# A change to a kernel

A Trainium2 kernel in Tile for eight cores. Each change is traced through the code before it is run; then its result is given, and at the end why.

## The inputs

From the reference program:

~~~python
kernel_name = 'mk_macaron_d1_jaxref_r8_d34b66'
~~~

The reference program's inputs, by name, type and shape, before any split over the cores:

~~~text
L0_attn_hidden_states: bfloat16 [1, 2048, 512]
L0_attn_Wq: bfloat16 [4096, 512]
L0_attn_Wk: bfloat16 [1024, 512]
L0_attn_Wv: bfloat16 [1024, 512]
L0_attn_Wo: bfloat16 [512, 4096]
L0_attn_Wg: bfloat16 [4096, 512]
L0_attn_Win: bfloat16 [32, 512]
L0_attn_dt_bias: bfloat16 [32]
L0_attn_A_log_bias: bfloat16 [32]
L0_attn_gnorm_w: bfloat16 [128]
L0_ffn_router_weight: bfloat16 [64, 512]
L0_ffn_router_bias: bfloat16 [64]
L0_ffn_expert_bias: bfloat16 [64, 512]
~~~

## The kernel

This version passes the check below.

~~~python
import numpy as np
import ml_dtypes
import concourse.bass as bass
import concourse.tile as tile
from concourse import mybir
BF = mybir.dt.bfloat16
F32 = mybir.dt.float32
ACT = mybir.ActivationFunctionType
ALU = mybir.AluOpType
PSUM = bass.MemoryType.PSUM
DRAM = bass.MemoryType.DRAM
GROUPS = [list(range(8))]
CORES = ("core_a", "core_b", "hbm")
P = 128
HID = 512
L = 2048
NCH = 16
NH = 4
def input_shard_spec():
    return {
        "L0_attn_Wq": (CORES, None),
        "L0_attn_Wk": (CORES, None),
        "L0_attn_Wv": (CORES, None),
        "L0_attn_Wg": (CORES, None),
        "L0_attn_Win": (CORES, None),
        "L0_attn_dt_bias": (CORES,),
        "L0_attn_A_log_bias": (CORES,),
        "L0_attn_Wo": (None, CORES),
    }
def _tables():
    inv = 1.0 / 10000.0 ** (np.arange(0, P, 2, dtype=np.float32) / P)
    ang = np.arange(L, dtype=np.float32)[None, :] * inv.astype(np.float32)[:, None]
    cos = np.concatenate([np.cos(ang), np.cos(ang)], 0)
    sin = np.concatenate([-np.sin(ang), np.sin(ang)], 0)
    idx = np.arange(P)
    b16 = lambda a: np.ascontiguousarray(a.astype(ml_dtypes.bfloat16))
    sel = np.zeros((P, 8, P), np.float32)
    for n in range(8):
        for s in range(8):
            for t in range(16):
                sel[s * 16 + t, n, n * 16 + t] = 1.0
    return dict(
        cs=b16(np.stack([cos, sin], 1)),
        ident=b16(np.eye(P)),
        ident32=np.eye(P, dtype=np.float32),
        ones=b16(np.full((P, P), 1.0 / P)),
        sel=b16(sel),
        tri=(idx[:, None] <= idx[None, :]).astype(np.float32),
        one32=np.ones((P, P), np.float32),
        mask=np.where(idx[None, :] >= idx[:, None], 0.0, -1e30).astype(np.float32),
    )
def kernel(tc: tile.TileContext, ins: dict, outs: list) -> None:
    from contextlib import ExitStack
    nc = tc.nc
    out = outs[0]
    x_d = ins["L0_attn_hidden_states"]
    with ExitStack() as es:
        const = es.enter_context(tc.tile_pool(name="const", bufs=1))
        big = es.enter_context(tc.tile_pool(name="big", bufs=1))
        work = es.enter_context(tc.tile_pool(name="work", bufs=2))
        small = es.enter_context(tc.tile_pool(name="small", bufs=4))
        psum = es.enter_context(tc.tile_pool(name="psum", bufs=1, space=PSUM))
        dram = es.enter_context(tc.tile_pool(name="dram", bufs=1, space=DRAM))
        def pst(tag, bufs, shape=(P, 512), dt=F32):
            return psum.tile(list(shape), dt, name="ps_" + tag, tag=tag, bufs=bufs)
        ET = mybir.EngineType
        es.enter_context(
            tc.manual_schedule(engines={ET.Activation, ET.PE, ET.DVE, ET.Pool, ET.SP})
        )
        nc.scalar.preload_act_table_set("natural_log_exp_and_others")
        pid = nc.sync.partition_id()
        xv = x_d.rearrange("o (a n r t) h -> (o r) a n t h", a=2, n=8, r=8, t=16)
        xb = []
        for a in range(2):
            t = big.tile([P, HID], BF, name=f"xb{a}", tag="vw", bufs=7)
            nc.sync.dma_start(
                out=t[:],
                in_=xv[bass.ds(pid, 1), a].rearrange("o n t h -> (o n) t h"),
            )
            xb.append(t)
        tab = _tables()
        def load_const(name, dt, q):
            arr = tab[name]
            d = nc.inline_tensor(arr, name=f"c_{name}")
            t = const.tile(list(arr.shape), dt, name=name)
            q.dma_start(out=t[:], in_=d[:])
            return t
        def load_in(name, shape, src, q=nc.sync):
            t = const.tile(shape, BF, name=name)
            q.dma_start(out=t[:], in_=src)
            return t
        def load_w(key, rows):
            nt = rows // P
            tag = {"Wq": "ktok", "Wg": "vtok", "Wo": "gate", "Wv": "vw", "Wk": "vw"}[key]
            t = big.tile([P, nt, HID], BF, name="raw_" + key, tag=tag, bufs={"gate": 4, "vw": 7}.get(tag, 1))
            nc.sync.dma_start(
                out=t[:], in_=ins["L0_attn_" + key].rearrange("(a p) h -> p a h", p=P)
            )
            return t
        ident = load_const("ident", BF, nc.gpsimd)
        rw = load_in("rw", [64, HID], ins["L0_ffn_router_weight"][:, :], nc.scalar)
        rbB = load_in("rbB", [P, 64], ins["L0_ffn_router_bias"][:].partition_broadcast(P))
        eb_raw = load_in("eb_raw", [64, HID], ins["L0_ffn_expert_bias"][:, :])
        eb = const.tile([64, HID], BF, name="eb")
        wv = load_w("Wv", 128)
        win = load_in("raw_Win", [NH, HID], ins["L0_attn_Win"][:, :])
        wk = load_w("Wk", 128)
        wq = load_w("Wq", 512)
        wg = load_w("Wg", 512)
        gw = load_in("gw", [P, 1], ins["L0_attn_gnorm_w"][:].unsqueeze(1))
        alog = load_in("alog", [P, NH], ins["L0_attn_A_log_bias"][:].partition_broadcast(P))
        dtb = load_in("dtb", [P, NH], ins["L0_attn_dt_bias"][:].partition_broadcast(P))
        wo = load_w("Wo", 512)
        tri = load_const("tri", F32, nc.gpsimd)
        one32 = load_const("one32", F32, nc.gpsimd)
        ident32 = load_const("ident32", F32, nc.gpsimd)
        ones = load_const("ones", BF, nc.gpsimd)
        mask = load_const("mask", F32, nc.gpsimd)
        nc.gpsimd.tensor_scalar(eb[:], eb_raw[:], 0.5, None, op0=ALU.mult)
        eps = const.tile([P, 1], F32, name="eps")
        nc.vector.memset(eps[:], 1e-5)
        sl = lambda i: slice(i * P, (i + 1) * P)
        rot = [0]
        def alt(shape=(P, 512), dt=F32):
            tags = [("y", 2), ("s", 1), ("c", 1), ("ss", 1), ("y", 2), ("o", 1)]
            t = tags[rot[0] % 6]
            rot[0] += 1
            return pst(t[0], t[1], shape, dt)
        rwT = const.tile([P, 4, 64], BF, name="rwT")
        rwT32 = const.tile([P, 4, 64], F32, name="rwT32")
        nws = const.tile([P, 64], F32, name="nws")
        id2 = const.tile([P, 64], BF, name="id2")
        neg1 = const.tile([P, P], BF, name="neg1")
        nc.vector.memset(neg1[:], -1.0)
        def w_r():
            pt = alt((P, 4, 64), BF)
            for kt in range(4):
                nc.tensor.transpose(pt[:, kt, :], rw[:, sl(kt)], ident[:64, :64])
            nc.scalar.copy(rwT[:], pt[:])
        def w_r2():
            pn = alt((P, 64))
            for kt in range(4):
                nc.tensor.matmul(
                    pn[:], neg1[:], rwT[:, kt, :], start=kt == 0, stop=kt == 3
                )
            nc.scalar.copy(nws[:], pn[:])
        def ln_stats(src, n=P):
            st = small.tile([P, 6], F32, name="st", tag="st")
            nc.vector.bn_stats(st[:n], src)
            mv = small.tile([P, 2], F32, name="mv", tag="mv")
            nc.vector.bn_aggr(mv[:n], st[:n])
            yield 0
            rs = small.tile([P, 1], F32, name="rs", tag="rs")
            nc.scalar.activation(rs[:n], mv[:n, 1:2], ACT.Ln, bias=eps[:n])
            nc.scalar.activation(rs[:n], rs[:n], ACT.Exp, scale=-0.5)
            return mv, rs
        def normed_T(src, mv, rs, dst, n=P):
            h = work.tile([P, HID], BF, name="h", tag="h")
            nc.vector.tensor_scalar(
                h[:n], src, mv[:n, 0:1], rs[:n], op0=ALU.subtract, op1=ALU.mult
            )
            yield 0
            p = pst("proj", 2, (P, 4, P), BF)
            for kt in range(4):
                nc.tensor.transpose(p[:, kt, :n], h[:n, sl(kt)], ident[:n, :n])
            nc.scalar.copy(
                dst.rearrange("p s k f -> p k s f"),
                p[:].rearrange("p k (s f) -> p k s f", s=2),
            )
        def ffn_steps(src, dst, n=P, ps=None, slow=False, pT=None, centre=False, xtag=None):
            lo = src.dtype == BF
            centre = centre or lo
            pj = ps or (lambda shape=(P, 512), dt=F32: pst("proj", 2, shape, dt))
            p = pT or (alt((P, 4, P), BF) if lo else pj((P, 4, P)))
            idt = ident if lo else ident32
            if pT is None:
                for kt in range(4):
                    nc.tensor.transpose(p[:, kt, :n], src[:, sl(kt)], idt[:n, :n])
            xT = work.tile([P, 4, P], BF if lo else F32, name="xT", tag="xT" if lo else "x2T", bufs=2 if lo else 1)
            nc.scalar.copy(xT[:, :, :n], p[:, :, :n])
            yield 0
            mv, rs = yield from ln_stats(src, n)
            if ps:
                ngm = small.tile([P, 1], F32, name="ngm", tag="ngm")
                nc.vector.tensor_scalar(ngm[:n], mv[:n, 0:1], -1.0, None, op0=ALU.mult)
                xc = work.tile([P, HID], F32, name="xc", tag="lt", bufs=1)
                nc.scalar.activation(xc[:n], src, ACT.Identity, bias=ngm[:n])
            elif centre and not lo:
                xc = work.tile([P, HID], F32, name="xc", tag="lt", bufs=1)
                nc.gpsimd.tensor_scalar(xc[:n], src, mv[:n, 0:1], None, op0=ALU.subtract)
            yield 0
            pl = (alt if lo else pj)((P, 64))
            wt = rwT if lo else rwT32
            for kt in range(4):
                nc.tensor.matmul(
                    pl[:n], xT[:, kt, :n], wt[:, kt, :], start=kt == 0, stop=kt == 3
                )
            yield 1
            lg = small.tile([P, 64], F32, name="lg", tag="lg", bufs=2)
            if lo:
                nc.vector.scalar_tensor_tensor(
                    lg[:n], nws[:n], mv[:n, 0:1], pl[:n], op0=ALU.mult, op1=ALU.add
                )
            nc.vector.scalar_tensor_tensor(
                lg[:n], lg[:n] if lo else pl[:n], rs[:n], rbB[:n], op0=ALU.mult, op1=ALU.add
            )
            m8 = small.tile([P, 8], F32, name="m8", tag="m8")
            nc.vector.max(m8[:n], lg[:n])
            nm = small.tile([P, 1], F32, name="nm", tag="nm")
            nc.vector.tensor_scalar(nm[:n], m8[:n, 0:1], -1.0, None, op0=ALU.mult)
            if slow:
                yield 0
            if lo:
                xc = work.tile([P, HID], F32, name="xc", tag=xtag, bufs=1)
                nc.vector.tensor_scalar(xc[:n], src, mv[:n, 0:1], None, op0=ALU.subtract)
            ex = small.tile([P, 64], F32, name="ex", tag="ex", bufs=2)
            z = small.tile([P, 1], F32, name="z", tag="z")
            nc.scalar.activation(ex[:n], lg[:n], ACT.Exp, bias=nm[:n], accum_out=z[:n])
            yield 1
            w = small.tile([P, 64], BF, name="w", tag="w")
            ws = small.tile([P, 1], F32, name="ws", tag="ws")
            nc.vector.scalar_tensor_tensor(
                w[:n], lg[:n], m8[:n, 7:8], ex[:n], op0=ALU.is_ge, op1=ALU.mult,
                accum_out=ws[:n],
            )
            if slow:
                yield 0
            pw = pj((64, P), BF)
            nc.tensor.transpose(pw[:, :n], w[:n], ident[:n, :n])
            s2 = small.tile([P, 1], F32, name="s2", tag="s2")
            nc.vector.reciprocal(s2[:n], z[:n])
            u = small.tile([P, 1], F32, name="u", tag="u")
            nc.vector.scalar_tensor_tensor(
                u[:n], ws[:n], s2[:n], rs[:n], op0=ALU.mult, op1=ALU.mult
            )
            yield 0
            wT = small.tile([64, P], BF, name="wT", tag="wT")
            nc.vector.tensor_copy(wT[:, :n], pw[:, :n])
            yield 0
            pm = pj()
            halves = (slice(0, 256), slice(256, HID)) if ps else (slice(0, HID),)
            for f in halves:
                nc.tensor.matmul(pm[:n, f], wT[:, :n], eb[:, f], start=True, stop=True)
            t = work.tile([P, HID], F32, name="t", tag="fft", bufs=2)
            if not (ps or centre):
                c = small.tile([P, 1], F32, name="c", tag="c")
                nc.vector.tensor_scalar(
                    c[:n], mv[:n, 0:1], u[:n], -0.5, op0=ALU.mult, op1=ALU.mult
                )
            nc.vector.tensor_scalar(u[:n], u[:n], 0.5, 1.0, op0=ALU.mult, op1=ALU.add)
            if not (ps or centre):
                nc.vector.tensor_scalar(
                    t[:n], src, u[:n], c[:n], op0=ALU.mult, op1=ALU.add
                )
            else:
                if ps:
                    yield 0
                f = halves[0]
                nc.vector.tensor_scalar(
                    t[:n, f], xc[:n, f], u[:n], mv[:n, 0:1], op0=ALU.mult, op1=ALU.add
                )
                for f in halves[1:]:
                    nc.scalar.activation(
                        t[:n, f], xc[:n, f], ACT.Identity, bias=mv[:n, 0:1], scale=u[:n]
                    )
            yield 1
            for f in halves:
                nc.vector.scalar_tensor_tensor(
                    dst[:, f], pm[:n, f], s2[:n], t[:n, f], op0=ALU.mult, op1=ALU.add
                )
        def exchange(cc, k, dst, src, pattern, repeat):
            kw = dict(repeat=pattern) if repeat else dict(rearrange=pattern)
            inc = cc.remote_dma_broadcast_einops(dst, src, remote_sem=cc.sems[k], **kw)
            cc.wait_inc(cc.sems[k], inc, acquire=[dst])
        evs = [big.tile([P, 2, 8, 4, 64], BF, name=f"ev{a}", tag=f"ev{a}") for a in range(2)]
        every = [big.tile([P, 4, 8, P], BF, name=f"hc{a}", tag=f"hc{a}") for a in range(2)]
        x1 = [big.tile([P, HID], F32, name=f"x1_{a}") for a in range(2)]
        cc1 = es.enter_context(ExitStack())
        ccg = cc1.enter_context(
            tc.collective(replica_groups=GROUPS, shared_outs=[e[:] for e in evs], sems=4)
        )
        def pre(a):
            t = x1[a]
            yield from ffn_steps(xb[a][:], t[:], xtag=("lt", "tmp")[a])
            mv, rs = yield from ln_stats(t[:])
            yield 1
            hn = work.tile([P, 2, 4, 64], BF, name="hn", tag="hn")
            yield from normed_T(t[:], mv, rs, hn[:])
            incs = [
                ccg.remote_dma_broadcast_einops(
                    evs[a][:, i],
                    hn[:, i],
                    remote_sem=ccg.sems[2 * a + i],
                    repeat="R p k f -> S p R k f",
                )
                for i in range(2)
            ]
            for i in range(2):
                ccg.wait_inc(ccg.sems[2 * a + i], incs[i], acquire=[evs[a][:, i]])
            yield 1
        def wT4(dst, srcs, scale=None):
            p = alt((P, 4, P), BF)
            for i, s in enumerate(srcs):
                nc.tensor.transpose(p[:, i, :], s, ident[:])
            if scale is None:
                nc.scalar.copy(dst, p[:])
            else:
                nc.scalar.activation(dst, p[:], ACT.Copy, scale=scale)
        wvT = const.tile([P, 4, 132], BF, name="wvT")
        wkT = const.tile([P, 4, P], BF, name="wkT")
        wgT = const.tile([P, NH, 4, P], BF, name="wgT")
        wqT = const.tile([P, NH, 4, P], BF, name="wqT")
        woT = const.tile([P, NH, HID], BF, name="woT")
        gw32 = const.tile([P, 1], F32, name="gw32")
        nA = const.tile([P, NH], F32, name="nA")
        def w_v():
            wT4(wvT[:, :, 0:P], [wv[:, 0, sl(k)] for k in range(4)])
            pw_ = alt((P, 4, NH), BF)
            for kt in range(4):
                nc.tensor.transpose(pw_[:, kt, :], win[:, sl(kt)], ident[:NH, :NH])
            nc.scalar.copy(wvT[:, :, P : P + NH], pw_[:])
        def w_k():
            wT4(wkT[:], [wk[:, 0, sl(k)] for k in range(4)])
        def w_g(h):
            wT4(wgT[:, h], [wg[:, h, sl(k)] for k in range(4)])
        def w_q(h):
            wT4(wqT[:, h], [wq[:, h, sl(k)] for k in range(4)])
        def w_o(h):
            wT4(
                woT[:, h, :].rearrange("p (a b) -> p a b", a=4),
                [wo[:, k, sl(h)] for k in range(4)],
                gw32[:],
            )
        def hcopy(a):
            for i in range(2):
                for kt in range(4):
                    nc.vector.tensor_copy(
                        every[a][:, kt, 4 * i : 4 * i + 4].rearrange(
                            "p n (r t) -> p n r t", r=8
                        ),
                        evs[a][:, i, :, kt, :].rearrange("p r (n t) -> p n r t", n=4),
                    )
        recv = [big.tile([P, 8, HID], BF, name=f"recv{a}") for a in range(2)]
        gate, qT, qe, vw, dec = {}, {}, {}, {}, {}
        ktok = big.tile([P, NCH, P], BF, name="ktok", tag="ktok")
        vtok = big.tile([P, NCH, P], BF, name="vtok", tag="vtok")
        bcol = big.tile([P, NCH, NH], F32, name="bcol")
        cdec = big.tile([P, NCH, NH], F32, name="cdec")
        wcol = big.tile([P, NCH, NH], F32, name="wcol")
        def grp(g, kt):
            return evs[g // 2][:, g % 2, :, kt, :].rearrange(
                "p r (n t) -> p n r t", n=4
            )
        zt = small.tile([P, NCH, NH], F32, name="zt", tag="zt", bufs=1)
        def v_dt(n2):
            p = alt((P, 2, 256))
            c0 = n2 * 2
            for j in range(2):
                for kt in range(4):
                    nc.tensor.matmul(
                        p[:, j, 0:132],
                        every[c0 // 8][:, kt, c0 % 8 + j, :],
                        wvT[:, kt, :],
                        start=kt == 0,
                        stop=kt == 3,
                    )
            nc.scalar.copy(vtok[:, c0 : c0 + 2, :], p[:, :, 0:P])
            nc.vector.tensor_tensor(
                zt[:, c0 : c0 + 2, :],
                p[:, :, P : P + NH],
                dtb[:].unsqueeze(1).broadcast_to([P, 2, NH]),
                op=ALU.add,
            )
        def dt_chain():
            W = NCH * NH
            s32 = lambda nm: small.tile([P, NCH, NH], F32, name=nm, tag=nm, bufs=1)
            fl = lambda t: t[:].rearrange("p a b -> p (a b)")
            na = s32("na")
            nc.vector.scalar_tensor_tensor(
                na[:], zt[:], -1.0, zt[:], op0=ALU.mult, op1=ALU.min
            )
            nc.scalar.activation(na[:], na[:], ACT.Exp)
            nc.scalar.activation(na[:], na[:], ACT.Ln, bias=1.0)
            dt = s32("dt")
            nc.vector.scalar_tensor_tensor(
                dt[:], zt[:], 0.0, na[:], op0=ALU.max, op1=ALU.add
            )
            g = s32("g")
            nc.vector.tensor_tensor(
                g[:], dt[:], nA[:].unsqueeze(1).broadcast_to([P, NCH, NH]), op=ALU.mult
            )
            nc.vector.tensor_scalar(dt[:], dt[:], 1e-18, None, op0=ALU.max)
            yield
            pg = alt((P, 2, W))
            nc.tensor.matmul(pg[:, 0, :], tri[:], fl(g), start=True, stop=True)
            nc.tensor.matmul(pg[:, 1, :], one32[:], fl(g), start=True, stop=True)
            Gc = s32("Gc")
            nc.vector.tensor_copy(fl(Gc), pg[:, 0, :])
            nc.scalar.activation(dt[:], dt[:], ACT.Ln)
            nc.scalar.activation(fl(cdec), pg[:, 1, :], ACT.Exp)
            yield
            pr = alt((W, P))
            nc.tensor.transpose(pr[:], fl(Gc), ident32[:])
            grow = small.tile([W, P], F32, name="grow", tag="grow", bufs=1)
            nc.vector.tensor_copy(grow[:], pr[:])
            erow = small.tile([W, P], BF, name="erow", tag="erow", bufs=1)
            nc.scalar.activation(erow[:], pr[:], ACT.Exp)
            nc.gpsimd.dma_start(out=gd[:], in_=grow[:])
            nc.gpsimd.dma_start(out=ed[:], in_=erow[:])
            nc.vector.tensor_tensor(bcol[:], dt[:], Gc[:], op=ALU.subtract)
            wl = s32("wl")
            nc.vector.tensor_tensor(fl(wl), pg[:, 1, :], fl(bcol), op=ALU.add)
            nc.scalar.activation(wcol[:], wl[:], ACT.Exp)
        gd = dram.tile([NCH * NH, P], F32, name="gd")
        ed = dram.tile([NCH * NH, P], BF, name="ed")
        def fetch(pair, which, store, q=nc.sync):
            if pair >= NCH // 2:
                return
            src = (gd, ed)[which]
            rs = slice(pair * 8, pair * 8 + 8)
            t = work.tile(
                [P, 8 * P], (F32, BF)[which], name=("Gb", "eGb")[which], tag=("Gb", "eGb")[which]
            )
            q.dma_start(
                out=t[:], in_=src[rs, :].rearrange("a b -> (a b)").partition_broadcast(P)
            )
            store[pair] = t[:].rearrange("p (n h i) -> p n h i", n=2, h=NH)
        def gate_mm(g, h, early=True):
            if g not in gate:
                gate[g] = big.tile([P, NH, 512], BF, name="gate", tag="gate", bufs=4)
            p = alt() if early else pst("proj", 2)
            for kt in range(4):
                nc.tensor.matmul(
                    p[:], wgT[:, h, kt, :], grp(g, kt), start=kt == 0, stop=kt == 3
                )
            sg = work.tile([P, 512], F32, name="sg", tag=("lt", "tmp")[h % 2], bufs=1)
            nc.scalar.activation(sg[:], p[:], ACT.Tanh, scale=0.5)
            return g, h, p, sg
        def gate_mul(g, h, p, sg):
            nc.vector.scalar_tensor_tensor(
                gate[g][:, h, :], sg[:], 1.0, p[:], op0=ALU.add, op1=ALU.mult
            )
        def gate_unit(g, h):
            gate_mul(*gate_mm(g, h))
        def qk_unit(g, h, early=False):
            if g not in qT:
                qT[g] = big.tile([P, NH + 1, 512], BF, name="qT", tag="qT", bufs=3)
            raw = work.tile([P, 512], BF, name="raw", tag="raw", bufs=4)
            sw = work.tile([P, 512], BF, name="sw", tag="sw", bufs=4)
            p = alt() if early else pst("proj", 2)
            for kt in range(4):
                w = wkT[:, kt, :] if h == 4 else wqT[:, h, kt, :]
                nc.tensor.matmul(p[:], w, grp(g, kt), start=kt == 0, stop=kt == 3)
            nc.scalar.copy(raw[:], p[:])
            nc.sync.dma_start(out=sw[0:64], in_=raw[64:128])
            nc.sync.dma_start(out=sw[64:128], in_=raw[0:64])
            return g, h, raw, sw
        def rope(unit):
            g, h, raw, sw = unit
            gs = slice(g * 512, (g + 1) * 512)
            nc.vector.tensor_tensor(raw[:], raw[:], cs_t[:, 0, gs], op=ALU.mult)
            nc.vector.tensor_tensor(sw[:], sw[:], cs_t[:, 1, gs], op=ALU.mult)
            nc.vector.tensor_tensor(qT[g][:, h, :], raw[:], sw[:], op=ALU.add)
        def k_transpose(g):
            p = pst("proj", 2, (P, 4, P), BF)
            for j in range(4):
                nc.tensor.transpose(p[:, j, :], qT[g][:, NH, sl(j)], ident[:])
            nc.vector.tensor_copy(ktok[:, g * 4 : g * 4 + 4, :], p[:])
        Gbs, eGbs, gms = {}, {}, {}
        def p_gm(c):
            if c >= NCH:
                return
            gm = work.tile([P, NH, P], F32, name="gm", tag="gm")
            nc.gpsimd.tensor_tensor(
                gm[:],
                Gbs[c // 2][:, c % 2],
                mask[:].unsqueeze(1).broadcast_to([P, NH, P]),
                op=ALU.add,
            )
            gms[c] = gm
        def a_dec(c):
            if c >= NCH:
                return
            gm = gms.pop(c)
            dec[c] = big.tile([P, NH, P], BF, name="dec", tag="dec", bufs=5)
            for h in range(NH):
                nc.scalar.activation(
                    dec[c][:, h, :], gm[:, h, :], ACT.Exp, bias=bcol[:, c, h : h + 1]
                )
        def p_vw(c):
            if c >= NCH - 1:
                return
            vw[c] = big.tile([P, NH, P], BF, name="vw", tag="vw", bufs=7)
            nc.gpsimd.tensor_tensor(
                vw[c][:],
                vtok[:, c, :].unsqueeze(1).broadcast_to([P, NH, P]),
                wcol[:, c, :].unsqueeze(2).broadcast_to([P, NH, P]),
                op=ALU.mult,
            )
        def p_qe(c):
            if c >= NCH:
                return
            if c > 0:
                qe[c] = big.tile([P, NH, P], BF, name="qe", tag="qe", bufs=3)
                (nc.gpsimd if c >= 13 else nc.vector).tensor_tensor(
                    qe[c][:],
                    qT[c // 4][:, 0:NH, sl(c % 4)],
                    eGbs[c // 2][:, c % 2],
                    op=ALU.mult,
                )
        state = {}
        def t_scores(c):
            if c >= NCH:
                return
            cs = sl(c % 4)
            qt = qT[c // 4]
            ps = pst("s", 1, (P, NH, P))
            nc.tensor.matmul(ps[:], qt[:, NH, cs], qt[:, 0:NH, cs], start=True, stop=True)
            state["s", c] = ps
        def v_sd(c):
            if c >= NCH:
                return
            sd = work.tile([P, NH, P], BF, name="sd", tag="sd")
            nc.vector.tensor_tensor(sd[:], state.pop(("s", c))[:], dec[c][:], op=ALU.mult)
            state["sd", c] = sd
        def t_y(c):
            py = pst("y", 2, (P, NH, P))
            nc.tensor.matmul(
                py[:], vtok[:, c, :], state.pop(("sd", c))[:], start=True, stop=c == 0
            )
            if c > 0:
                sb = state["S"]
                for h in range(NH):
                    nc.tensor.matmul(
                        py[:, h, :], sb[:, h, :], qe[c][:, h, :], start=False, stop=h == NH - 1
                    )
            state["py", c] = py
        def t_cs(c):
            if c >= NCH - 1:
                return
            pc = pst("c", 1, (P, NH, P))
            nc.tensor.matmul(pc[:], ktok[:, c, :], vw[c][:], start=True, stop=True)
            state["pc"] = pc
        def p_S(c):
            if c >= NCH - 1 or c == 0:
                return
            tmp = work.tile([P, NH, P], F32, name="tmp", tag="tmp", bufs=1)
            nc.gpsimd.tensor_tensor(
                tmp[:],
                state["S"][:],
                cdec[:, c, :].unsqueeze(2).broadcast_to([P, NH, P]),
                op=ALU.mult,
            )
            state["tmp"] = tmp
        def v_S(c):
            if c >= NCH - 1:
                return
            pc = state.pop("pc")
            sb = work.tile([P, NH, P], BF, name="sb", tag="sb")
            if c == 0:
                nc.vector.tensor_copy(sb[:], pc[:])
            else:
                nc.vector.tensor_tensor(sb[:], pc[:], state.pop("tmp")[:], op=ALU.add)
            state["S"] = sb
        def a_sq(c):
            sq = work.tile([P, NH, P], BF, name="sq", tag="sq")
            nc.scalar.activation(sq[:], state["py", c][:], ACT.Square)
            state["sq", c] = sq
        def v_yg(c):
            yg = work.tile([P, NH, P], BF, name="yg", tag="yg", bufs=3)
            nc.vector.tensor_tensor(
                yg[:], state.pop(("py", c))[:], gate[c // 4][:, :, sl(c % 4)], op=ALU.mult
            )
            state["yg", c] = yg
        def t_ss(c):
            pss = pst("ss", 1, (P, NH, P))
            nc.tensor.matmul(
                pss[:], ones[:], state.pop(("sq", c))[:], start=True, stop=True
            )
            state["ss", c] = pss
        def a_ln(c):
            lt = work.tile([P, NH, P], F32, name="lt", tag="lt", bufs=1)
            nc.scalar.activation(lt[:], state.pop(("ss", c))[:], ACT.Ln, bias=eps[:])
            state["lt", c] = lt
        def a_rr(c):
            lt = state.pop(("lt", c))
            rr = work.tile([P, NH, P], BF, name="rr", tag="rr")
            nc.scalar.activation(rr[:], lt[:], ACT.Exp, scale=-0.5)
            state["rr", c] = rr
        def v_yn(c):
            if c < 0:
                return
            yg = state["yg", c]
            nc.vector.tensor_tensor(yg[:], yg[:], state.pop(("rr", c))[:], op=ALU.mult)
        def t_o(c):
            if c < 0:
                return
            yg = state.pop(("yg", c))
            po = pst({NCH - 1: "c", NCH - 2: "s"}.get(c, "o"), 1)
            for h in range(NH):
                nc.tensor.matmul(
                    po[:], yg[:, h, :], woT[:, h, :], start=h == 0, stop=h == NH - 1
                )
            state["po", c] = po
        def a_ob(c):
            if c < 0:
                return
            if c % 2 == 0 and c < NCH - 2:
                state["o"] = work.tile([P, 2, HID], BF, name="ob", tag="ob")
            nc.scalar.copy(state["o"][:, c % 2, :], state.pop(("po", c))[:])
        def send(c, lone=False):
            if c < 0 or (c % 2 == 0 and not lone):
                return
            n = c % 8
            lo = n if lone else n - 1
            exchange(
                cc,
                c - 6 if lone else c // 2,
                recv[c // 8][:, lo : n + 1, :],
                state["o"][:, lo % 2 : n % 2 + 1, :],
                "R (S t) c f -> S (R t) c f",
                False,
            )
        ov = out.rearrange("o (a n r t) h -> (o a) n t r h", a=2, n=8, r=8, t=16)
        def finish_steps(a, n0, n1, res, k, ps=None, off=0, brk=(1, 3, 5, 7)):
            np_ = (n1 - n0) * 16
            pT = None
            if ps:
                pa = ps()
                nc.tensor.matmul(
                    pa[:np_], id2[:, off:], res, start=True, stop=False,
                    skip_group_check=True,
                )
                pT = ps((P, 4, P))
                for kt in range(4):
                    nc.tensor.matmul(
                        pT[:, kt, :np_],
                        res[:, sl(kt)],
                        id2[:, off:],
                        start=kt == 0,
                        stop=False,
                        skip_group_check=True,
                    )
                yield 0
            else:
                pa = pst("proj", 2)
            new = []
            for n in range(n0, n1):
                nc.tensor.matmul(
                    pa[:np_],
                    sel[:, n - n0, :np_],
                    recv[a][:, n, :],
                    start=n == n0 and not ps,
                    stop=n == n1 - 1,
                    skip_group_check=bool(ps),
                )
                new.append(n)
                if n not in brk:
                    continue
                if ps:
                    for m in new:
                        for kt in range(4):
                            nc.tensor.matmul(
                                pT[:, kt, :np_],
                                recv[a][:, m, sl(kt)],
                                sel[:, m - n0, :np_],
                                start=False,
                                stop=m == n1 - 1 and kt == 3,
                                skip_group_check=True,
                            )
                new = []
                yield 0
            if ps:
                x2 = pa
            else:
                x2 = work.tile([P, HID], F32, name="x2", tag="x2", bufs=2)
                nc.vector.tensor_tensor(x2[:np_], pa[:np_], res, op=ALU.add)
            yield 1
            ob = work.tile([P, HID], BF, name="fo", tag="fo", bufs=2)
            yield from ffn_steps(x2[:np_], ob[:np_], np_, ps, k == 0, pT, k == 1)
            yield 0
            for i, f in enumerate((slice(0, 256), slice(256, HID)) if ps else (slice(0, HID),)):
                exchange(
                    cc, 10 + k + i, fin[a][n0 * 16 : n1 * 16, :, f], ob[:np_, f],
                    "R p f -> S p R f", True,
                )
            yield 1
            for n in range(n0, n1):
                if (k == 0 and n in (2, 5)) or (k == 1 and n == 3):
                    yield 1
                q = (nc.sync, nc.scalar, nc.gpsimd)[0 if k == 2 or n < (2, 3)[k] else 2]
                q.dma_start(out=ov[a, n], in_=fin[a][n * 16 : (n + 1) * 16])
            yield 1
        pend = []
        def U(g, h):
            pend.append(qk_unit(g, h, True))
        def R():
            if pend:
                rope(pend.pop(0))
        gates = [(g, h) for g in range(4) for h in range(NH)]
        def ng(n=1):
            for _ in range(n):
                gate_unit(*gates.pop(0))
        def warm():
            p = pst("proj", 2)
            nc.tensor.matmul(
                p[:], ident[:], wqT[:, 0].rearrange("p a b -> p (a b)"), start=True, stop=True
            )
        G_ = dict(A=pre(0), B=pre(1))
        W_ = dict(r=w_r, n=w_r2, v=w_v, k=w_k)
        for w_ in """
            r A1 n A2 A3 A4 B1 B2 A5 B3 A6 v A7 A8 k q0 A9 Q1 B4 D D D D A10 E1 A11 A12 c B5
            q2 D D B6 B7 q3 B8 g0 g1 U4 B9 B10 g2 U0 B11 B12 h g3
        """.split():
            if w_[0] in "AB":
                next(G_[w_[0]], None)
            elif w_[0] == "q":
                w_q(int(w_[1]))
            elif w_[0] == "g":
                w_g(int(w_[1]))
            elif w_[0] == "D":
                warm()
            elif w_[0] == "U":
                U(0, int(w_[1]))
            elif w_ == "Q1":
                qp = alt((P, 4, P), BF)
                for i in range(4):
                    nc.tensor.transpose(qp[:, i, :], wq[:, 1, sl(i)], ident[:])
            elif w_ == "E1":
                nc.scalar.copy(wqT[:, 1], qp[:])
            elif w_ == "c":
                cs_t = load_const("cs", BF, nc.gpsimd)
            elif w_[0] == "h":
                hcopy(0)
            else:
                W_[w_]()
        nc.gpsimd.tensor_tensor(id2[:], ident[:, :64], ident[:, 64:], op=ALU.add)
        nc.gpsimd.tensor_scalar(nws[:], nws[:], 1.0 / HID, None, op0=ALU.mult)
        nc.gpsimd.tensor_tensor(
            rwT32[:], rwT[:], nws[:].unsqueeze(1).to_broadcast([P, 4, 64]), op=ALU.add
        )
        nc.vector.tensor_scalar(gw32[:], gw[:], 0.5, None, op0=ALU.mult)
        nc.scalar.activation(nA[:], alog[:], ACT.Exp)
        nc.vector.tensor_scalar(nA[:], nA[:], -1.0, None, op0=ALU.mult)
        cc1.close()
        for n2 in range(4):
            v_dt(n2)
        U(0, 1)
        U(0, 2)
        hcopy(1)
        R()
        for n2 in range(4, 8):
            v_dt(n2)
        sel = load_const("sel", BF, nc.sync)
        fin = [
            big.tile([P, 8, HID], BF, name=f"fin{a}", tag=f"hc{a}") for a in range(2)
        ]
        cc = es.enter_context(
            tc.collective(
                replica_groups=GROUPS,
                shared_outs=[t[:] for t in recv + fin],
                sems=14,
            )
        )
        va = dt_chain()
        next(va)
        U(0, 3)
        w_o(0)
        w_o(1)
        next(va)
        R()
        U(1, 4)
        list(va)
        w_o(2)
        w_o(3)
        R()
        U(1, 0)
        R()
        fetch(0, 0, Gbs, nc.gpsimd)
        fetch(0, 1, eGbs, nc.gpsimd)
        U(1, 1)
        R()
        U(1, 2)
        R()
        U(1, 3)
        R()
        nc.scalar.preload_act_table_set("exp_and_others")
        p_gm(0)
        p_gm(1)
        ng(1)
        ng(1)
        k_transpose(0)
        fetch(1, 0, Gbs)
        fetch(1, 1, eGbs)
        ng(1)
        R()
        ng(2)
        a_dec(0)
        ng(1)
        R()
        a_dec(1)
        ng(1)
        R()
        p_gm(2)
        p_qe(0)
        p_qe(1)
        p_gm(3)
        fetch(2, 0, Gbs)
        fetch(2, 1, eGbs)
        p_vw(0)
        p_vw(1)
        ng(1)
        R()
        k_transpose(1)
        U(2, 4)
        ng(1)
        a_dec(2)
        p_gm(4)
        p_vw(2)
        ng(2)
        a_dec(3)
        p_gm(5)
        p_vw(3)
        fetch(3, 0, Gbs)
        R()
        ng(2)
        a_dec(4)
        p_vw(4)
        p_vw(5)
        ng(3)
        t_scores(0)
        v_sd(0)
        nc.scalar.preload_act_table_set("natural_log_exp_and_others")
        U(2, 0)
        U(2, 1)
        units = [(2, 2), (2, 3)] + [(3, h) for h in (4, 0, 1, 2, 3)]
        fa = finish_steps(0, 0, 8, x1[0][:], 0)
        fa_at = {(8, 0): 1, (8, 1): 1, (9, 1): 1, (10, 0): 1, (10, 1): 1, (11, 0): 2,
                 (11, 1): 1, (12, 2): 1, (12, 0): 1, (12, 1): 1, (13, 0): 1, (13, 1): 1, (14, 0): 1,
                 }
        def fa_step(c, i):
            for _ in range(fa_at.get((c, i), 0)):
                next(fa)
        done_k = [2]
        def split_x1():
            xs = work.tile([P, 2, HID], BF, name="xs", tag="gm")
            nc.gpsimd.tensor_copy(xs[64:128, 0], x1[1][64:128])
            nc.gpsimd.tensor_tensor(
                xs[64:128, 1], x1[1][64:128], xs[64:128, 0], op=ALU.subtract
            )
            nc.sync.dma_start(out=xs[0:64, 0], in_=xs[64:128, 1])
            return xs
        for c in range(NCH - 1):
            t_y(c)
            t_scores(c + 1)
            t_cs(c)
            fa_step(c, 2)
            t_o(c - 2)
            p_S(c)
            a_sq(c)
            a_dec(c + 5)
            v_sd(c + 1)
            v_S(c)
            v_yn(c - 1)
            fa_step(c, 0)
            t_ss(c)
            a_ob(c - 2)
            a_ln(c)
            if c < NCH - 2:
                a_rr(c)
            v_yg(c)
            if pend:
                u = pend.pop(0)
                rope(u)
                if u[1] == 4:
                    done_k.append(u[0])
            if units:
                u = units.pop(0)
                pend.append(qk_unit(*u))
            if done_k and c % 4 == 2:
                k_transpose(done_k.pop(0))
            p_qe(c + 2)
            p_vw(c + 6)
            p_gm(c + 6)
            send(c - 2, c >= 14)
            if c % 2 == 0:
                if c:
                    fetch(c // 2 + 2, 1, eGbs)
                fetch(c // 2 + 4, 0, Gbs)
            fa_step(c, 1)
            if c == NCH - 6:
                xs = split_x1()
        ptags = [0]
        def palt(shape=(P, 512), dt=F32):
            t = [("s", 1), ("y", 2), ("c", 1), ("y", 2), ("ss", 1)][ptags[0] % 5]
            ptags[0] += 1
            return pst(t[0], t[1], shape, dt)
        fc = finish_steps(1, 5, 8, xs[:, 0], 2, palt, 16, (5, 6, 7))
        ops = dict(y=t_y, sq=a_sq, rr=a_rr, ss=t_ss, ln=a_ln, o=t_o, yn=v_yn, yg=v_yg)
        for w_ in """            y15 sq15 rr14 A Bi B ss15 ln15 rr15 A A B B o13 yn14 B b13 B o14 B yg15 yn15 B b14 B o15 A C1
            B b15 A B C2 B B C3 B B A C3 C4 C5 C6 C7 C8 C9 C10 B C11 C12 C13 C14 C15 B C16
        """.split():
            name = w_.rstrip("0123456789")
            n = int(w_[len(name) :] or 0)
            if w_ == "Bi":
                fb = finish_steps(1, 0, 5, x1[1][0:80], 1, brk=(1, 3, 4))
            elif name == "A":
                next(fa)
            elif name == "B":
                next(fb)
            elif name == "C":
                next(fc)
            elif name == "b":
                if n == 14:
                    state["o"] = work.tile([P, 2, HID], BF, name="ob", tag="ob")
                a_ob(n)
                send(n, True)
            else:
                ops[name](n)
        list(fb)
        list(fc)
~~~

## The check

Each version is built for the chip and then run in the instruction-level simulator with its race detector on. The run must end, and the outputs must be finite and agree with the reference within bounds. A version can fail by a data race, a semaphore race, a deadlock, NaN or inf, wrong values, a read of memory that it has not written, or a refusal by the build. The simulator fills memory that was never written with NaN and refuses most reads of bytes that still belong to an earlier tile. Tile gives a tile its slot at its first write; tiles of one tag take their slots in the order in which the code first writes them, while other ready work may be reordered; a deadlock over slots is found when the kernel is built.

## Change 1, to the kernel above

~~~diff
--- before.py
+++ after.py
@@ -704,13 +704,14 @@
         def warm():
             p = pst("proj", 2)
             nc.tensor.matmul(
-                p[:], ident[:], wqT[:, 0].rearrange("p a b -> p (a b)"), start=True, stop=True
-            )
+                p[:], ident[:], wkT[:].rearrange("p a b -> p (a b)"), start=True, stop=True
+            )
+        held = {}
         G_ = dict(A=pre(0), B=pre(1))
         W_ = dict(r=w_r, n=w_r2, v=w_v, k=w_k)
         for w_ in """
-            r A1 n A2 A3 A4 B1 B2 A5 B3 A6 v A7 A8 k q0 A9 Q1 B4 D D D D A10 E1 A11 A12 c B5
-            q2 D D B6 B7 q3 B8 g0 g1 U4 B9 B10 g2 U0 B11 B12 h g3
+            r A1 n A2 A3 A4 B1 B2 A5 B3 A6 v A7 A8 k Q0 A9 Q1 B4 D D D A10 E0 E1 A11 A12 c B5
+            q2 D D B6 B7 q3 B8 g0 g1 B9 B10 U4 g2 U0 B11 B12 h g3
         """.split():
             if w_[0] in "AB":
                 next(G_[w_[0]], None)
@@ -722,12 +723,15 @@
                 warm()
             elif w_[0] == "U":
                 U(0, int(w_[1]))
-            elif w_ == "Q1":
+            elif w_[0] == "Q":
+                n = int(w_[1])
                 qp = alt((P, 4, P), BF)
                 for i in range(4):
-                    nc.tensor.transpose(qp[:, i, :], wq[:, 1, sl(i)], ident[:])
-            elif w_ == "E1":
-                nc.scalar.copy(wqT[:, 1], qp[:])
+                    nc.tensor.transpose(qp[:, i, :], wq[:, n, sl(i)], ident[:])
+                held[n] = qp
+            elif w_[0] == "E":
+                n = int(w_[1])
+                nc.scalar.copy(wqT[:, n], held.pop(n)[:])
             elif w_ == "c":
                 cs_t = load_const("cs", BF, nc.gpsimd)
             elif w_[0] == "h":
~~~

### Trace

1. Inventory.
- `warm` multiplies `ident` by `wkT[:]` in place of `wqT[:, 0]`. The output is still tag "proj", 2 banks.
- `held = {}` is a new Python dict.
- In the schedule string, `q0` becomes `Q0`, four `D` become three, and `E0` is added before `E1`. `U4` moves from before `B9 B10` to after them.
- The `Q1` and `E1` branches become generic over a digit. They touch alt PSUM tags, `wq` and `wqT`.

2. Is the new operand of `warm` legal and written? `wkT` is `const.tile([P, 4, P], BF)`, so `"p a b -> p (a b)"` gives [128, 512] in bf16, the same as `wqT[:, 0]`. The output is 512 fp32, which is 2 KiB or one bank. Its writer is `wT4(wkT[:], ...)` in `w_k`, whose `nc.scalar.copy(dst, p[:])` fills all 4 × 128 columns. Token `k` stands before `Q0`, `A9`, `Q1`, `B4` and the first `D`, so the write precedes every `warm` read in program order and Tile adds the dependency from PE to ACT. That matters because `wqT[:, 0]` is now written only at `E0`, after the first three `D` tokens. The old operand there would have been unwritten, and the new one is not.

3. Does token parsing reach the right branches? `Q0` fails the tests for "A"/"B", "q", "g", "D" and "U", then meets `w_[0] == "Q"`, giving n = 0. `E0` and `E1` meet `w_[0] == "E"`. Besides these, only `Q1` in that string begins with Q or E. `held[0]` is set at `Q0` and `held[1]` at `Q1`; `E0` pops 0 and `E1` pops 1, each present. Reassigning `qp` loses nothing, since the dict keeps both tiles. The kernel-level `n` is not a free variable that any of the helper functions reads: `hcopy`, `finish_steps`, `send` and `ffn_steps` bind their own.

4. Holding a bank across other allocations could deadlock: which tag does `Q0` hold, and who wants it before `E0`? The rotation is y, s, c, ss, y, o. Calls in order:
- r #0 y
- A1 #1 s
- n #2 c
- A4 #3 ss
- B1 #4 y
- v #5 o and #6 y
- k #7 s
- Q0 #8 c
- Q1 #9 ss
- B4 #10 y
- q2 #11 o
- q3 #12 y
- g0 #13 s
- g1 #14 c
- U4 #15 ss
- g2 #16 y

`A5` to `A9` make no alt call: `pw` and `pm` use `pj`, which is "proj". Between `Q0` and `E0` only ss and y are taken. The next c is g1 and the next ss after `Q1` is `U4`, both well after `E0 E1`.

5. Is the bank that `Q0` takes free? Its former c holder is `pn` of `w_r2`, whose last reader is `nc.scalar.copy(nws[:], pn[:])`, issued long before. Tile makes the transposes wait for that release. `B4` takes y at #10; the two latest y tiles are #4, read by the `xT` copy in `B1`, and #6, read by the `wvT` copy in `v`. Both reads come earlier in the code. No allocation waits for a later token.

6. Are the four transposes of `Q0` sound in one bank? They write disjoint columns of a [128, 4, 128] bf16 tile, 1 KiB in a 2 KiB bank. The Trainium skill's PSUM page says a PE transpose of 2-byte elements overwrites and never accumulates, and that unit step with even runs puts each element at its own address. Each slice is a run of 128 starting at a multiple of 256 bytes, so the copy at `E0` sees complete data.

7. Who reads `wqT[:, 0]`, and is it filled in time? The first reader is `U0` through `wqT[:, h, kt, :]` with h = 0, after `E0` in the string. `E0` copies all of `held[0]` into `wqT[:, 0]`, the same source slices `wq[:, 0, sl(i)]` that `w_q(0)` used. `wq` shares tag "ktok" with the later `ktok` tile, whose first write is in `k_transpose(0)`, far behind; all four reads of `wq` (Q0, Q1, q2, q3) precede it.

8. Three `D` instead of four: does the "proj" sequence still work? Holders run `pw` (A6, read in A7), `pm` (A8, read by DVE in A9), D, D, D, then the `normed_T` tile at A12. The first D takes the bank of `pw` and the second that of `pm`, both read before in code order. A D tile has no reader, so its only accessor is its matmul and it frees at once. Parity of slots shifts by one, but nothing names a slot. Later `D D`, `B6` and `B8` follow the same pattern, with `pm` of B8 read in `B9`.

9. Moving `U4` behind `B9 B10`: `B9` is DVE work, `scalar_tensor_tensor` into `x1[1]` then `bn_stats` and `bn_aggr`. `B10` is two ACT activations. Neither calls `alt`, so #15 remains `U4`'s ss and every later tag is unchanged. Neither writes `evs[0]`, `wkT`, `raw` or `sw`. `U4` still follows `A12`, where `ccg.wait_inc` acquires `evs[0][:, i]`, and still precedes `B12`, where the second pair of broadcasts is sent. Semaphores 0 to 3 and their increments keep their order.

10. Could the new ACT order block? `B10`'s Ln needs `mv` from `B9`, which needs the PE product of `B8`; all precede `U4`. The small tags "st", "mv" and "rs" see the same allocation order, as `U4` uses only "raw", "sw", "qT" and its PSUM tag "ss". `pend` still receives U4, then U0, so the `R()` calls pair with the same units.

11. Weighing. The riskiest new access is the `warm` read of the new weight table, closed by token `k` before the first `D`. Next is the bank held from `Q0` to `E0`, closed by the rotation count, which gives no c until `g1`. The arithmetic of every output is unchanged. No fault is found, and the version is forecast to pass.

Verdict before the run: it passes the check (chance of passing: 96 in 100).

### Result

The version passed the check.

## Why change 1 passed

A near version read memory that it had not written, or went out of bounds:

~~~text
concourse.bass_interp.WorkerFailure: Worker process crashed during simulation: 1 (exit code 1), 2 (exit code 1), 3 (exit code 1), 4 (exit code 1), 5 (exit code 1), 6 (exit code 1), 7 (exit code 1), 8 (exit code 1)
Worker 1 raised RuntimeError: Attempt to read data for sbuf tensor wqT_178 (id: 42) accessed memory that's uninitialized
(The other workers' errors are in this exception's `raised`, and on stderr.)
~~~

From that version to this one:

~~~diff
--- before.py
+++ after.py
@@ -705,5 +705,5 @@
             p = pst("proj", 2)
             nc.tensor.matmul(
-                p[:], ident[:], wqT[:, 0].rearrange("p a b -> p (a b)"), start=True, stop=True
+                p[:], ident[:], wkT[:].rearrange("p a b -> p (a b)"), start=True, stop=True
             )
         held = {}
~~~

In the kernel before the change `q0` ran `w_q(0)` before the first `D`, so `wqT[:, 0]` was written before `warm` read it. The changed string splits that job: `Q0` only transposes into a PSUM tile kept in `held`, and the copy `nc.scalar.copy(wqT[:, n], held.pop(n)[:])` waits for `E0`, which stands after `Q1 B4 D D D A10`. Three `warm` calls therefore come before any write of `wqT[:, 0]`.

The new operand `wkT[:].rearrange("p a b -> p (a b)")` keeps this right: `wT4(wkT[:], ...)` under token `k`, before `Q0`, fills all [128, 512] elements, and Tile orders each matmul after that copy.

The near version differs only in `warm` still reading `wqT[:, 0]`. Its message names the tensor, `wqT_178`, and says it "accessed memory that's uninitialized". It does not name the instruction; the first `D` is likely, being the earliest reader in the code. The deciding rule, that a version can fail by a read of memory that it has not written, is the check's own, and the message shows it applied. The matmul's product in `p` has no reader, and the run shown is the simulator's, so it does not say what the unwritten weights would do on a chip.

The trace in hindsight. Step 2 decided it: it places the `wkT` write at `k`, before every `D`, and observes that the old operand would have been unwritten, which is the near version's failure. One clause is false: step 3 lists `hcopy` among the helpers that bind their own `n`, but `hcopy` has no variable `n`, only the letter in its rearrange patterns and the keyword `n=4`. The conclusion of step 3 holds all the same, because no helper reads the kernel-level `n`. The rotation in step 4 recounts correctly from #0 to #16, with tag c taken by `Q0` at #8 and next by `g1` at #14. The result settles the doubts about the banks held until `E0 E1`, the three `D` tokens and the later `U4`, for the simulator.

To carry over. When a weight copy is split into a transpose and a later copy, list every reader placed between the two, including warm-up matmuls whose output is discarded, and check that each one's operand is already written.
